# Graph convolution over a dense adjacency plus a top-4 similarity graph

A Trainium2 kernel in raw Bass, and a series of changes to it. Each change is traced through the code, then its result is given.

The kernel streams 128 x 2048 adjacency blocks through a four-slot ring and multiplies them on the Tensor engine, which accumulates in PSUM banks. A second sweep makes z, split into z_hi and z_lo. A loop over 64 row tiles then scores each tile against all 8192 columns in five chunks and keeps the top four, while products with the first quarter of the scaled hw2_table rows (w_first) are slipped into bank 7. A last pass multiplies by the other three quarters (w_all) and joins the saved partial sums, with neighbour rows gathered for the output. SP issues most of the bulk loads and stores, Pool, ACT, DVE and PE each run their own stream, and counted semaphores, some with an initial credit, order every hand-over.

## The inputs

The reference program's inputs, by name, type and shape:

~~~text
x: float32 [8192, 128]
adj: float32 [8192, 8192]
L0_gnn_W1: float32 [128, 128]
L0_gnn_b1: float32 [128]
L0_gnn_W2: float32 [128, 128]
L0_gnn_b2: float32 [128]
~~~

## The kernel

This version passes the check below. Parts that the changes do not touch are left out, as marked.

~~~python
from contextlib import ExitStack
import concourse.bass as bass
import concourse.mybir as mybir
import numpy as np
P = 128
N = 8192
D = 128
TILES = N // P
SLAB = 512
SLABS = N // SLAB
QT = SLAB // P
QUADS = TILES // QT
GROUPS = 8
SPG = SLABS // GROUPS
QPG = QUADS // GROUPS
PREPS = 4
PREP_SLABS = PREPS
PREP_TILES = TILES // PREPS
BATCHES = QUADS // PREPS
PREP_FIRST = 2
PARTS = 4
PART_QUADS = QUADS // PARTS
PART_TILES = TILES // PARTS
RING = 4
BLOCK = QT * SLAB
HALVES = 2
HALF = BLOCK // HALVES
HIGHS = 4
TOPK = 4
PADT = 2
CHUNKS = (((4, False, True), (3, True, False), (4, False, True), (3, True, False), (2, False, False)),
          ((3, True, True), (4, False, True), (3, True, False), (4, False, False), (2, True, False)))
NCHUNKS = len(CHUNKS[0])
CLAMPS = 2
assert all(sum(c[0] for c in cs) == SLABS and sum(c[2] for c in cs) == CLAMPS for cs in CHUNKS)
EARLY = PART_TILES + 4
EARLY_SLABS = (TILES - EARLY) // QT
LAST_QUADS = QUADS - PART_QUADS
EPS_LN = 1e-5
EPS_DIST = 1e-10
SLOPE = 0.1
def build(nc, x, at_blocks, w1, b1, w2, b2, out, w_table, hw2_table, partials):
    f32, f32r, bf16, u32 = mybir.dt.float32, mybir.dt.float32r, mybir.dt.bfloat16, mybir.dt.uint32
    ALU = mybir.AluOpType
    ACT = mybir.ActivationFunctionType
    AX = mybir.AxisListType
    ds = bass.ds
    x_tiles = x.rearrange("(t p) d -> p t d", p=P)
    out_tiles = out.rearrange("(t p) d -> p t d", p=P)
    hw2_tiles = hw2_table.rearrange("(t p) d -> p t d", p=P)
    w_tiles = w_table.rearrange("(t p) d -> p t d", p=P)
    def known(g):
        return QPG * g
    def order1(g):
        n = known(g)
        at_pos = [QUADS - 2 * (n - i) + 1 if g == 1 else (i + 1) * QUADS // n - 1 for i in range(n)]
        others = iter(range(n, QUADS))
        return [(at_pos.index(pos), True) if pos in at_pos else (next(others), False) for pos in range(QUADS)]
    def mults_through(g, pos):
        return sum(mult for _, mult in order1(g)[:pos + 1])
    def mults_before(g):
        return sum(SPG * known(i) for i in range(g))
    MULTS1 = mults_before(GROUPS)
    READS1 = SLABS * QUADS
    blocks2 = [(slab, q) for slab in range(SLABS) for q in range(known(slab // SPG), QUADS)]
    start2 = [[b[0] for b in blocks2].index(slab) for slab in range(SLABS)] + [len(blocks2)]
    READS2 = len(blocks2)
    READS3 = SLABS * PART_QUADS
    assert READS1 % RING == 0 and READS2 % RING == 0 and PART_QUADS == RING == QT
    ADDS = QUADS - 1
    GATHERS = QT * TOPK
    CONSTANTS = 12
    ADD_CREDIT = RING
    MULT_CREDIT = RING
    HALF_CREDIT = HALVES * RING
    TURN = 1
    ctx = ExitStack()
    with ctx:
        def sb(name, shape, dt=f32):
            return ctx.enter_context(nc.sbuf_tensor(name, shape, dt))
        def sem(name):
            return ctx.enter_context(nc.semaphore(name))
        place = [-(-nc.sbuf_base // 32) * 32]
        def room(nbytes):
            place[0] += nbytes
            return place[0] - nbytes
        def at(offset, name, shape, dt=f32):
            return nc.alloc_sbuf_tensor_at(name, shape, dt, offset=offset)
        def sb(name, shape, dt=f32):
            size = int(np.prod(shape[1:])) * {f32: 4, f32r: 4, u32: 4, bf16: 2}[dt]
            return at(room(-(-size // 32) * 32), name, shape, dt)
        r1 = room(4 * (N + PADT * P))
        xu = at(r1, "xu", [P, N])
        z_hi = at(r1, "z_hi", [P, N + PADT * P], f32r)
        w_hi = at(r1, "w_hi", [P, TILES, D], f32r)
        r2 = room(4 * (N + PADT * P))
# ... lines 97 to 102 left out
        hw2_out = at(r2 + 18432, "hw2_out", [P, PREP_TILES, D])
        z_lo = at(r2, "z_lo", [P, N + PADT * P], f32r)
        w_lo = at(r2, "w_lo", [P, TILES, D], f32r)
        r3 = room(4 * N)
        hw1 = at(r3, "hw1", [P, TILES, D])
        y_lo = at(r3, "y_lo", [P, TILES, D], f32r)
        row0 = at(r3, "row0", [P, N])
        w_all = at(r3, "w_all", [P, TILES, D])
        r4 = room(4 * N)
        y_hi = at(r4, "y_hi", [P, TILES, D], f32r)
# ... lines 113 to 170 left out
        psum = ctx.enter_context(nc.psum_tensor("psum", [P, 8 * SLAB], f32))
        def bank(i, n=1):
            return psum[:, i * SLAB:(i + n) * SLAB]
# ... lines 174 to 255 left out
        def wait_alone(eng, signal, value):
            eng.wait_ge(signal, value)
            eng.sem_inc(waits_passed, 1)
        def split2(k):
            return k, 16 * ((READS1 + k) // RING + 1), k % RING, k
        def early(slab, pos):
            return (slab * PART_QUADS + (READS2 + pos),
                    slab * (16 * PART_QUADS // RING) + 16 * ((READS1 + READS2 + pos) // RING + 1), pos % RING)
        def split3(slab, pos):
            return (slab * LAST_QUADS + (READS2 + READS3 + pos),
                    slab * (16 * LAST_QUADS // RING) + 16 * ((READS1 + READS2 + READS3 + pos) // RING + 1),
                    pos % RING, slab * LAST_QUADS + (READS2 + pos))
        def arrived(eng, this):
            eng.wait_ge(block_loaded[this[2]], this[1])
        def arrived1(eng, slab, pos):
            eng.wait_ge(block_loaded[pos % RING], slab * (16 * QUADS // RING) + 16 * (pos // RING + 1))
        def products_done(eng, count):
            eng.wait_ge(halves, count * HALVES + HALF_CREDIT)
        def each_tile(eng, tile):
            with eng.Fori(0, PART_TILES // 2 + 1) as pair:
                for u in range(2):
                    tile(lambda k, c=0, u=u: pair * (2 * k) + (u * k + c), u)
            for t in range(PART_TILES + 2, EARLY):
                tile(lambda k, c=0, t=t: t * k + c, t % 2, single=t)
            with eng.Fori(0, EARLY_SLABS) as slab:
                for q in range(QT):
                    tile(lambda k, c=0, q=q: slab * (QT * k) + ((EARLY + q) * k + c), q % 2, slab=slab, q=q)
        block = ctx.enter_context(nc.Block())
        @block.sync
        def _(sp):
# ... lines 286 to 291 left out
            def load(slab, q, slot):
                sp.dma_start(ring[:, slot, :], at_blocks[slab, q, :, :]).then_inc(block_loaded[slot], 16)
# ... lines 294 to 309 left out
            def slot_free(this):
                wait_alone(sp, halves, this[0] * HALVES + (HALF_CREDIT - HALVES * (RING - 1)))
# ... lines 312 to 319 left out
            def reload(slab, pos):
                slot_free(split3(slab, pos))
                load(slab, PART_QUADS + pos, pos % RING)
            def load_early(slab):
                for pos in range(PART_QUADS):
                    slot_free(early(slab, pos))
                    load(slab, pos, pos)
            def store_w(part):
                sp.wait_ge(w_made, part + 1)
                t = slice(part * PART_TILES, (part + 1) * PART_TILES)
                sp.dma_start(w_tiles[:, t, :], w_all[:, t, :] if part else w_first[:, :, :]).then_inc(w_stored, 16)
            def load_x(slab):
                sp.dma_start(xs[:, :].rearrange("p (c d) -> p c d", d=D),
                             x_tiles[:, ds(slab * QT, QT), :]).then_inc(xs_loaded, 16)
            def store_out(slab):
                sp.dma_start(out_tiles[:, ds(slab * QT, QT), :],
                             outs[:, :].rearrange("p (c d) -> p c d", d=D)).then_inc(out_stored, 16)
            def load_part(slab):
                sp.dma_start(part_in[:, :], partials[:, ds(slab * SLAB, SLAB)]).then_inc(part_loaded, 16)
            def store_part(slab):
                wait_alone(sp, part_saved, slab + (1 + TURN))
                sp.dma_start(partials[:, ds(slab * SLAB, SLAB)], part_out[:, :]).then_inc(part_stored, 16)
            load_early(0)
            sp.wait_ge(hw2_stored, 16 * PREPS)
            sp.dma_start(w_first[:, :, :], hw2_tiles[:, 0:PART_TILES, :]).then_inc(hw2_loaded, 16)
            store_w(0)
            with sp.Fori(1, EARLY_SLABS + 1) as slab:
                load_early(slab)
                store_part(slab - 1)
            load_early(EARLY_SLABS + 1)
            sp.wait_ge(row_free, 2 + TILES - 1)
            sp.dma_start(w_all[:, PART_TILES:, :], hw2_tiles[:, PART_TILES:, :]).then_inc(hw2_loaded, 16)
            with sp.Fori(EARLY_SLABS + 2, SLABS - 1) as slab:
                load_early(slab)
            for part in range(1, PARTS):
                store_w(part)
            load_early(SLABS - 1)
            for pos in range(LAST_QUADS):
                reload(0, pos)
                if pos == RING:
                    sp.wait_ge(part_saved, SLABS + TURN)
                    sp.dma_start(partials[:, EARLY_SLABS * SLAB:], part_late[:, :]).then_inc(part_stored, 16)
            sp.wait_ge(part_stored, 16 * (EARLY_SLABS + 1 + TURN))
            load_part(0)
            for pos in range(LAST_QUADS):
# ... lines 365 to 367 left out
                if pos == PART_QUADS + 3:
                    sp.wait_ge(oT_ps, 1)
                    load_part(1)
            with sp.Fori(2, SLABS) as slab:
                for pos in range(LAST_QUADS):
                    reload(slab, pos)
# ... lines 374 to 387 left out
            store_out(SLABS - 1)
            sp.wait_ge(w_stored, 16 * PARTS)
            sp.wait_ge(out_stored, 16 * SLABS)
        @block.gpsimd
        def _(pool):
            nc.gpsimd.memset(b2row[:, :], 0.0).then_inc(row0_clear, 1)
            made = [0]
            def constant(ins):
                made[0] += 1
                ins.then_inc(const_made, 1)
                pool.wait_ge(const_made, made[0])
            constant(nc.gpsimd.memset(ident[:, :], 0.0))
            constant(nc.gpsimd.affine_select(out=ident[:, :], in_=ident[:, :], compare_op=ALU.not_equal, fill=1.0,
                                             base=0, pattern=[[-1, P]], channel_multiplier=1))
            constant(nc.gpsimd.memset(ones[:, :], 1.0))
            constant(nc.gpsimd.memset(neg_ones[:, :], -1.0))
            constant(nc.gpsimd.memset(eps_ln[:, :], EPS_LN))
            constant(nc.gpsimd.memset(eps_dist[:, :], EPS_DIST))
            constant(nc.gpsimd.memset(part_rows[:, :], 0.0))
            for r in (0, 32, 64):
                constant(nc.gpsimd.memset(part_rows[r:r + 1, :], 1.0))
            constant(nc.gpsimd.memset(z_hi[:, N:N + PADT * P].bitcast(f32), 0.0))
            constant(nc.gpsimd.memset(z_lo[:, N:N + PADT * P].bitcast(f32), 0.0))
            assert made[0] == CONSTANTS
            with pool.Fori(0, SLABS) as slab:
                wait_alone(pool, y_made, slab + 1)
                wait_alone(pool, d_row_ps, slab + TURN)
                nc.gpsimd.tensor_tensor(diag[:, :].rearrange("p (c i) -> p c i", c=QT),
                                        ident[:, :].unsqueeze(1).to_broadcast([P, QT, P]),
                                        deg[:, ds(slab * QT, QT)].unsqueeze(2).to_broadcast([P, QT, P]),
                                        ALU.mult).then_inc(diag_made, 1)
            pool.wait_ge(d_row_ps, SLABS + TURN)
            for u in range(2):
                for z2, z in ((z2_hi, z_hi), (z2_lo, z_lo)):
                    zt = z[:, u * P:(u + 1) * P].bitcast(f32)
                    nc.gpsimd.tensor_tensor(z2[:, u, :], zt, zt, ALU.add).then_inc(z2_made, 1)
            pool.wait_ge(sq_lo_made, SLABS)
            for u in range(2):
                nc.gpsimd.memset(top_v[u][:, :], 0.0).then_inc(tops_clear, 1)
                nc.gpsimd.memset(top_i[u][:, :], 0).then_inc(tops_clear, 1)
            pool.wait_ge(tops_clear, 4)
            def tile(at_tile, u, slab=None, q=None, single=None):
                wait_alone(pool, row_free, at_tile(1, 1))
                for kept, found in ((v_all, top_v), (i_all, top_i)):
                    nc.gpsimd.tensor_copy(kept[:, ds(at_tile(1), 1), :].rearrange("p a k -> p (a k)"),
                                          found[u][:, 0:TOPK]).then_inc(top_saved, 1)
                start = 0
                for i, (size, _, mine) in enumerate(CHUNKS[u]):
                    if mine:
                        wait_alone(pool, score_saved, at_tile(NCHUNKS, i + 1 + 2))
                        part = rows[u][:, start * SLAB:(start + size) * SLAB]
                        nc.gpsimd.tensor_scalar(part, part, 0.0, None, ALU.min).then_inc(clamped, 1)
                    start += size
                wait_alone(pool, score_ps, at_tile(NCHUNKS, NCHUNKS))
                for z2, z in ((z2_hi, z_hi), (z2_lo, z_lo)):
                    zt = z[:, ds(at_tile(P, 2 * P), P)].bitcast(f32)
                    nc.gpsimd.tensor_tensor(z2[:, u, :], zt, zt, ALU.add).then_inc(z2_made, 1)
            each_tile(pool, tile)
            for u in range(2):
                pool.wait_ge(row_free, TILES + 1 + u)
                nc.gpsimd.tensor_copy(v_all[:, TILES + u, :], top_v[u][:, 0:TOPK]).then_inc(top_saved, 1)
                nc.gpsimd.tensor_copy(i_all[:, TILES + u, :], top_i[u][:, 0:TOPK]).then_inc(top_saved, 1)
            pool.wait_ge(top_saved, 2 * (PADT + TILES))
            pool.wait_ge(w_stored, 16 * PARTS)
            def gathers(slab, first):
                if not first:
                    pool.wait_ge(gathered, slab * (16 * GATHERS))
                    wait_alone(pool, near_made, slab * QT)
                nc.gpsimd.tensor_copy(gather_i[:, :],
                                      i_all[:, ds(slab * QT + PADT, QT), :].rearrange("p a k -> p (a k)")
                                      ).then_inc(gather_i_made, 1)
                wait_alone(pool, gather_i_made, slab + 1)
                for c in range(GATHERS):
                    nc.gpsimd.indirect_dma_start(
                        gat[:, c * D:(c + 1) * D], None, w_table[:, :],
                        bass.IndirectOffsetOnAxis(ap=gather_i[:, c:c + 1], axis=0)).then_inc(gathered, 16)
# ... lines 464 to 467 left out
        def _(act):
# ... lines 469 to 475 left out
            def root_of(slab):
                act.wait_ge(rowsum_ps, slab + (1 + TURN))
                nc.scalar.activation(root[:, 0:QT], row_ps[:, ds(slab * QT, QT)], ACT.Sqrt).then_inc(root_made, 1)
            def y_high(slab):
                wait_alone(act, y_made, slab + 1)
                nc.scalar.activation(y_hi[:, ds(slab * QT, QT), :], hw1[:, ds(slab * QT, QT), :],
                                     ACT.Copy).then_inc(y_hi_made, 1)
            def normalise(part):
                wait_alone(act, centred, part + 1)
                nc.scalar.activation(square[:, :, :], xn[:, ds(part * PREP_TILES, PREP_TILES), :],
                                     ACT.Square).then_inc(squared, 1)
                act.wait_ge(var_made, part + 1)
                nc.scalar.activation(std[:, :], var[:, :], ACT.Sqrt, bias=eps_ln[:, 0:1],
                                     scale=1.0 / D).then_inc(std_made, 1)
            def prepare(part):
                wait_alone(act, normed, part + 1)
                def relu(b):
                    nc.scalar.activation(hs[:, :, :], xn[:, ds(b * QT, QT), :], ACT.Relu).then_inc(h_made, 1)
# ... lines 494 to 506 left out
                act.dma_start(hw2_tiles[:, ds(part * PREP_TILES, PREP_TILES), :],
                              hw2_out[:, :, :]).then_inc(hw2_stored, 16)
            def sweep1(g, slab, first=False):
                prep = g * SPG < PREP_SLABS
                if not first:
                    root_of(slab - 1)
                if prep:
                    if not first:
                        wait_alone(act, hw2_stored, slab * 16)
                    normalise(slab)
                if first:
# ... lines 518 to 531 left out
            def high_parts(this):
                arrived(act, this)
                for hf in range(HALVES):
                    act.wait_ge(halves, this[0] * HALVES + (hf + HALF_CREDIT - HIGHS + 1))
                    nc.scalar.activation(a_hi[:, (HALVES * this[2] + hf) % HIGHS, :],
                                         ring[:, this[2], hf * HALF:(hf + 1) * HALF],
                                         ACT.Copy).then_inc(hi_made, 1)
            def split_squares(slab):
                wait_alone(act, sq_ps, slab + 1)
                nc.scalar.activation(nsq[:, ds(slab * SLAB, SLAB)], bank(5), ACT.Copy)
                nc.scalar.activation(sq_col[:, ds(slab * QT, QT)], bank(6)[:, 0:QT], ACT.Copy, scale=-1.0)
                nc.scalar.activation(nsq_col[:, ds(slab * QT, QT)], bank(6)[:, 0:QT],
                                     ACT.Copy).then_inc(sq_hi_made, 1)
                wait_alone(act, sq_rest, slab + (1 + TURN))
                nc.scalar.activation(sq_mid[:, :], rest[:, :], ACT.Copy)
                nc.scalar.activation(nsq[32:64, ds(slab * SLAB, SLAB)], rest[32:64, :],
                                     ACT.Copy).then_inc(sq_mid_made, 1)
            def z_parts(slab):
                wait_alone(act, z_slab_made, slab + 1)
                nc.scalar.activation(z_hi[:, ds(slab * SLAB, SLAB)], z_slab[:, :], ACT.Copy).then_inc(z_hi_made, 1)
                nc.scalar.activation(zsq[:, :], z_slab[:, :], ACT.Square).then_inc(zsq_made, 1)
            for k in range(READS2 + 4):
                if k < READS2:
# ... lines 555 to 561 left out
                if k - 1 in start2:
                    slab = start2.index(k - 1)
                    if slab:
                        z_parts(slab - 1)
# ... lines 566 to 570 left out
            def similarities(t):
                kv = kern[:, t, :].rearrange("p t k -> p (t k)")
                nc.scalar.activation(kv, v_all[:, PADT + t.start:PADT + t.stop, :].rearrange("p t k -> p (t k)"),
                                     ACT.Sqrt, bias=eps_dist[:, 0:1], scale=-1.0).then_inc(dist_made, 1)
                act.wait_ge(dist_made, 1 + (t.start > 0))
                nc.scalar.activation(kv, kv, ACT.Exp, scale=-0.5).then_inc(kern_made, 1)
            def roots(t):
                act.wait_ge(sum2_made, 1 + (t.start > 0))
                nc.scalar.activation(root[:, t], rowsum[:, t], ACT.Sqrt).then_inc(root2_made, 1)
            def save_part(slab, ps):
                wait_alone(act, halves, slab * (PART_QUADS * HALVES)
                           + ((READS2 + PART_QUADS) * HALVES + HALF_CREDIT))
                wait_alone(act, part_stored, slab * 16 + 16 * TURN)
                nc.scalar.activation(part_out[:, :], ps, ACT.Copy).then_inc(part_saved, 1)
            def tile(at_tile, u, slab=None, q=None, single=None):
                def negate(i):
                    act.wait_ge(score_saved, at_tile(NCHUNKS, i + 1 + 2))
                    start = sum(c[0] for c in CHUNKS[u][:i])
                    part = rows[u][:, start * SLAB:(start + CHUNKS[u][i][0]) * SLAB]
                    nc.scalar.activation(part, part, ACT.Copy, scale=-1.0).then_inc(negated, 1)
                if single == PART_TILES + 2:
                    act.wait_ge(top_saved, 2 * (PADT + PART_TILES))
                    similarities(slice(0, PART_TILES))
                if single == PART_TILES + 3:
                    roots(slice(0, PART_TILES))
                act.wait_ge(row_free, at_tile(1, 1))
                start = 0
                for i, (size, upper, pools) in enumerate(CHUNKS[u]):
                    wait_alone(act, score_ps, at_tile(NCHUNKS, i + 1))
                    nc.scalar.activation(rows[u][:, start * SLAB:(start + size) * SLAB], bank(4 * upper, size),
                                         ACT.Identity if pools else ACT.Relu, scale=1.0 if pools else -1.0,
                                         bias=(nsq_col if pools else sq_col)[:, ds(at_tile(1), 1)]
                                         ).then_inc(score_saved, 1)
                    if i and not CHUNKS[u][i - 1][2] and CHUNKS[u][i - 1][0] == 4:
                        negate(i - 1)
                    if not pools and size < 4:
                        negate(i)
                    start += size
                if q == QT - 1:
                    save_part(slab, bank(7))
            each_tile(act, tile)
            act.wait_ge(top_saved, 2 * (PADT + TILES))
            similarities(slice(PART_TILES, TILES))
            roots(slice(PART_TILES, TILES))
            for part in range(1, PARTS):
                t = slice(part * PART_TILES, (part + 1) * PART_TILES)
                act.wait_ge(w_made, part + 1)
                nc.scalar.activation(w_hi[:, t, :], w_all[:, t, :], ACT.Copy).then_inc(w_hi_made, 1)
            for i in range(SLABS - EARLY_SLABS):
                products_done(act, READS2 + (EARLY_SLABS + i + 1) * PART_QUADS)
                nc.scalar.activation(part_late[:, i * SLAB:(i + 1) * SLAB], bank(7 - i), ACT.Copy).then_inc(part_saved, 1)
            act.wait_ge(part_stored, 16 * (EARLY_SLABS + TURN))
            act.wait_ge(w_stored, 16)
            for pos in range(LAST_QUADS):
                high_parts(split3(0, pos))
            def out_to_sbuf(slab, odd):
                products_done(act, slab * LAST_QUADS + (READS2 + READS3 + LAST_QUADS))
                nc.scalar.activation(oT[:, :], bank(odd), ACT.Copy).then_inc(oT_made, 1)
            def last_pass(slab, odd):
                for pos in range(LAST_QUADS):
                    high_parts(split3(slab, pos))
                    if pos == 1:
                        out_to_sbuf(slab - 1, 1 - odd)
                    if pos == PART_QUADS + 1:
                        act.wait_ge(oT_ps, slab)
            last_pass(1, 1)
            with act.Fori(1, SLABS // 2) as pair:
                for odd in range(2):
                    last_pass(pair * 2 + odd, odd)
            out_to_sbuf(SLABS - 1, 1)
        @block.vector
        def _(dve):
# ... lines 643 to 646 left out
            def step(ins):
                steps[0] += 1
                ins.then_inc(dve_step, 1)
                dve.wait_ge(dve_step, steps[0])
            def inverse_root(dst, src, rt, nt):
                step(nc.vector.reciprocal(dst, rt))
                step(nc.vector.tensor_tensor(nt, dst, dst, ALU.mult))
                step(nc.vector.tensor_tensor(nt, nt, src, ALU.mult))
                step(nc.vector.tensor_scalar(nt, nt, -0.5, 1.5, ALU.mult, ALU.add))
                step(nc.vector.tensor_tensor(dst, dst, nt, ALU.mult))
# ... lines 657 to 672 left out
            LT = PREP_TILES
            for g in range(GROUPS):
                prep = g * SPG < PREP_SLABS
                def sweep1(slab, first=False):
                    if prep:
# ... lines 678 to 680 left out
                        dve.wait_ge(ln_step, slab * 3 + 1)
                        nc.vector.tensor_scalar(mean[:, :], mean[:, :], 1.0 / D, None, ALU.mult).then_inc(ln_step, 1)
                        dve.wait_ge(ln_step, slab * 3 + 2)
                        nc.vector.tensor_tensor(xq, xq, mean[:, :].unsqueeze(2).to_broadcast([P, LT, D]),
                                                ALU.subtract).then_inc(centred, 1)
                    arrived1(dve, slab, 0)
                    arrived1(dve, slab, 1)
# ... lines 688 to 712 left out
                if g == 0:
                    sweep1(0, True)
                with dve.Fori(max(SPG * g, 1), SPG * (g + 1)) as slab:
                    sweep1(slab)
            def low_parts(this):
                for hf in range(HALVES):
                    here = slice(hf * HALF, (hf + 1) * HALF)
                    dve.wait_ge(hi_made, this[3] * HALVES + (hf + 1))
                    nc.vector.tensor_tensor(ring_lo[:, this[2], here], ring[:, this[2], here],
                                            a_hi[:, (HALVES * this[2] + hf) % HIGHS, :].bitcast(f32),
                                            ALU.subtract).then_inc(lo_made, 1)
            def split_squares(slab):
                if slab:
                    dve.wait_ge(sq_lo_made, slab)
                dve.wait_ge(sq_hi_made, slab + 1)
                nc.vector.tensor_tensor(rest[:, :], bank(5), nsq[:, ds(slab * SLAB, SLAB)],
                                        ALU.subtract).then_inc(sq_rest, 1)
                dve.wait_ge(sq_mid_made, slab + 1)
                dve.wait_ge(sq_rest, slab + (1 + TURN))
                nc.vector.tensor_tensor(nsq[64:96, ds(slab * SLAB, SLAB)], rest[64:96, :], sq_mid[64:96, :],
                                        ALU.subtract).then_inc(sq_lo_made, 1)
            def z_of(slab):
                up = bank(slab % 4)
                dve.wait_ge(d_row_made, slab + (1 + TURN))
                products_done(dve, start2[slab + 1])
                if slab:
                    dve.wait_ge(zsq_made, slab)
                if slab >= SPG:
                    nc.vector.tensor_tensor(u_sum[:, :], up, xu[:, ds(slab * SLAB, SLAB)],
                                            ALU.add).then_inc(u_step, 1)
                    dve.wait_ge(u_step, slab - (SPG - 1))
                    nc.vector.tensor_tensor(u_sum[:, :], u_sum[:, :], d_row[:, :], ALU.mult).then_inc(z_scaled, 1)
                else:
                    nc.vector.tensor_tensor(u_sum[:, :], up, d_row[:, :], ALU.mult).then_inc(z_scaled, 1)
                dve.wait_ge(z_scaled, slab + 1)
                nc.vector.tensor_scalar(u_sum[:, :], u_sum[:, :], b1c[:, 0:1], None, ALU.add).then_inc(z_shifted, 1)
                dve.wait_ge(z_shifted, slab + 1)
                nc.vector.scalar_tensor_tensor(z_slab[:, :], u_sum[:, :], SLOPE, u_sum[:, :], ALU.mult,
                                               ALU.max).then_inc(z_slab_made, 1)
            def z_low(slab):
                dve.wait_ge(z_hi_made, slab + 1)
                nc.vector.tensor_tensor(z_lo[:, ds(slab * SLAB, SLAB)], z_slab[:, :],
                                        z_hi[:, ds(slab * SLAB, SLAB)].bitcast(f32),
                                        ALU.subtract).then_inc(z_made, 1)
            dve.wait_ge(partial_saved, SLABS - SPG)
            dve.wait_ge(hw2_stored, 16 * PREPS)
            for k in range(READS2 + 4):
                if k < QUADS:
                    dve.wait_ge(y_hi_made, k + 1)
                    t = slice(k * QT, (k + 1) * QT)
                    nc.vector.tensor_tensor(y_lo[:, t, :], hw1[:, t, :], y_hi[:, t, :].bitcast(f32),
                                            ALU.subtract).then_inc(y_lo_made, 1)
                if k < READS2:
                    low_parts(split2(k))
                if k == 2:
                    degrees(SLABS - 1)
                    nc.vector.tensor_copy(rowsum[:, :], row_ps).then_inc(rowsum_saved, 1)
                if k - 3 in start2[1:]:
                    split_squares(start2.index(k - 3) - 1)
                if k in start2[1:]:
                    z_of(start2.index(k) - 1)
                if k - 1 in start2[1:]:
                    z_low(start2.index(k - 1) - 1)
            dve.wait_ge(sq_lo_made, SLABS)
            dve.wait_ge(tops_clear, 4)
            dve.sem_inc(row_free, 2)
            def degrees2(t):
                dve.wait_ge(root2_made, 1 + (t.start > 0))
                inverse_root(deg2[:, t], rowsum[:, t], root[:, t], newton[:, t])
            def sums2(t):
                dve.wait_ge(kern_made, 1 + (t.start > 0))
                step(nc.vector.tensor_reduce(near_sum[:, t], kern[:, t, :], AX.X, ALU.add))
                nc.vector.tensor_tensor(rowsum[:, t], rowsum[:, t], near_sum[:, t], ALU.add).then_inc(sum2_made, 1)
                dve.wait_ge(sum2_made, 1 + (t.start > 0))
            def tile(at_tile, u, slab=None, q=None, single=None):
                if single == PART_TILES + 2:
                    dve.wait_ge(rowsum_saved, 1)
                    sums2(slice(0, PART_TILES))
                if single == PART_TILES + 3:
                    degrees2(slice(0, PART_TILES))
                    dve.wait_ge(hw2_loaded, 16)
                    scale_w(0)
                dve.wait_ge(negated, at_tile(NCHUNKS - CLAMPS, NCHUNKS - CLAMPS))
                wait_alone(dve, clamped, at_tile(CLAMPS, CLAMPS))
                nc.vector.max(top_v[u][:, :], rows[u][:, :]).then_inc(max_found, 1)
                wait_alone(dve, max_found, at_tile(1, 1))
                nc.vector.max_index(top_i[u][:, :], top_v[u][:, :], rows[u][:, :]).then_inc(row_free, 1)
            def scale_w(part):
                t = slice(part * PART_TILES, (part + 1) * PART_TILES)
                w = w_all[:, t, :] if part else w_first[:, :, :]
                nc.vector.tensor_tensor(w, w, deg2[:, t].unsqueeze(2).to_broadcast([P, PART_TILES, D]),
                                        ALU.mult).then_inc(w_made, 1)
            def low_w(part):
                t = slice(part * PART_TILES, (part + 1) * PART_TILES)
                dve.wait_ge(w_hi_made, part)
                nc.vector.tensor_tensor(w_lo[:, t, :], w_all[:, t, :], w_hi[:, t, :].bitcast(f32),
                                        ALU.subtract).then_inc(w_lo_made, 1)
            each_tile(dve, tile)
            sums2(slice(PART_TILES, TILES))
            degrees2(slice(PART_TILES, TILES))
            dve.wait_ge(hw2_loaded, 32)
            for part in range(1, PARTS):
                scale_w(part)
                if part > 1:
                    low_w(part - 1)
            low_w(PARTS - 1)
            def neighbour(slab, c):
                if c == 0:
                    dve.wait_ge(gathered, slab * (16 * GATHERS) + 16 * GATHERS)
                rows_c = gat[:, c * TOPK * D:(c + 1) * TOPK * D]
                g3 = rows_c.rearrange("p (k d) -> p k d", d=D)
                weights = kern[:, ds(slab * QT + c, 1), :].rearrange("p t k -> p (t k)")
                nc.vector.tensor_tensor(g3, g3, weights.unsqueeze(2).to_broadcast([P, TOPK, D]),
                                        ALU.mult).then_inc(near_step, 1)
                wait_alone(dve, near_step, slab * QT + (c + 1))
                nc.vector.tensor_reduce(near[:, c * D:(c + 1) * D], rows_c.rearrange("p (k d) -> p d k", d=D),
                                        AX.X, ALU.add).then_inc(near_made, 1)
# ... lines 830 to 849 left out
            def last_pass(slab):
                for pos in range(LAST_QUADS):
                    low_parts(split3(slab, pos))
                    if 2 <= pos < 2 + QT:
                        neighbour(slab - 1, pos - 2)
                    if QUADS // 2 <= pos < QUADS // 2 + 4:
                        output(slab - 1, pos - QUADS // 2)
# ... lines 857 to 865 left out
        def _(pe):
# ... lines 867 to 874 left out
            def prepare(b):
                pe.wait_ge(h_made, b + 1)
                for c in range(QT):
                    ins = nc.tensor.transpose(bank(4)[:, c * P:(c + 1) * P], hs[:, c, :], ident[:, :])
                ins.then_inc(hT_ps, 1)
                pe.wait_ge(hT_made, b + 1)
                for c in range(QT):
                    ins = nc.tensor.matmul(bank(5, 2)[:, c * 2 * D:(c + 1) * 2 * D], hT[:, c * P:(c + 1) * P],
                                           w12[:, :, :].rearrange("p w d -> p (w d)"), start=True, stop=True)
                ins.then_inc(hw_ps, 1)
            def product(dst, q, slot, first, last):
                for c in range(QT):
                    ins = nc.tensor.matmul(dst, hw1[:, q * QT + c, :], ring[:, slot, c * SLAB:(c + 1) * SLAB],
                                           start=first and c == 0, stop=last and c == QT - 1)
                ins.then_inc(multiplied, 1)
# ... lines 890 to 926 left out
            def squares(slab):
                pe.wait_ge(zsq_made, slab + 1)
                pe.wait_ge(sq_rest, slab + TURN)
                nc.tensor.matmul(bank(5), neg_ones[:, :], zsq[:, :], start=True, stop=True)
                for c in range(QT):
                    ins = nc.tensor.matmul(bank(6)[:, c:c + 1], zsq[:, c * P:(c + 1) * P], neg_ones[:, 0:1],
                                           start=True, stop=True)
                ins.then_inc(sq_ps, 1)
            pe.wait_ge(partial_saved, SLABS - SPG)
            for k in range(READS2 + 2):
                if k < READS2:
                    slab, q = blocks2[k]
                    first, last = k == start2[slab], k + 1 == start2[slab + 1]
                    if k < QUADS:
                        pe.wait_ge(y_lo_made, k + 1)
                    if first and slab >= 4:
                        pe.wait_ge(z_scaled, slab - 3)
                    split_product(bank(slab % 4), y_hi, y_lo, q, split2(k), first, last)
# ... lines 945 to 948 left out
                if k - 1 in start2[1:]:
                    squares(start2.index(k - 1) - 1)
            def early_product(dst, slab, q):
                this = early(slab, q)
                arrived(pe, this)
                for c in range(QT):
                    ins = nc.tensor.matmul(dst, w_first[:, q * QT + c, :], ring[:, this[2], c * SLAB:(c + 1) * SLAB],
                                           start=q == 0 and c == 0, stop=q == PART_QUADS - 1 and c == QT - 1)
                ins.then_inc(halves, HALVES)
            def tile(at_tile, u, slab=None, q=None, single=None):
                pe.wait_ge(z2_made, at_tile(2, 2))
                start = 0
                for i, (size, upper, _) in enumerate(CHUNKS[u]):
                    if u == 0 and i == 1:
                        pe.wait_ge(sq_lo_made, SLABS)
                        pe.wait_ge(z_made, SLABS)
                    if i == 4 and slab is not None:
                        if q == 0:
                            pe.wait_ge(part_saved, slab + TURN)
                            pe.wait_ge(w_made, 1)
                        early_product(bank(7), slab, q)
                    pe.wait_ge(score_saved, at_tile(NCHUNKS, i + 1))
                    cols = [slice((start + c) * SLAB, (start + c + 1) * SLAB) for c in range(size)]
                    for c, j in enumerate(cols):
                        nc.tensor.matmul(bank(4 * upper + c), z2_hi[:, u, :], z_hi[:, j], start=True, stop=False)
                        nc.tensor.matmul(bank(4 * upper + c), z2_hi[:, u, :], z_lo[:, j], start=False, stop=False)
                    for c, j in enumerate(cols):
                        nc.tensor.matmul(bank(4 * upper + c), z2_lo[:, u, :], z_hi[:, j], start=False, stop=False)
                    for c, j in enumerate(cols):
                        ins = nc.tensor.matmul(bank(4 * upper + c), part_rows[:, :],
# ... lines 979 to 981 left out
            pe.wait_ge(z_scaled, SLABS)
            pe.wait_ge(z_made, CHUNKS[0][0][0])
            each_tile(pe, tile)
            pe.wait_ge(part_saved, EARLY_SLABS + TURN)
            for q in range(PART_QUADS):
                early_product(bank(7), EARLY_SLABS, q)
            pe.wait_ge(score_saved, 2 + TILES * NCHUNKS)
            with pe.Fori(EARLY_SLABS + 1, SLABS) as slab:
                for q in range(PART_QUADS):
                    early_product(psum[:, ds(slab * -SLAB + (EARLY_SLABS + 7) * SLAB, SLAB)], slab, q)
            def transposes(slab, first=False):
                pe.wait_ge(oT_made, slab + 1)
                if not first:
                    pe.wait_ge(outs_made, slab)
                pe.wait_ge(part_loaded, slab * 16 + 16)
                for c in range(QT):
                    here = slice(c * P, (c + 1) * P)
                    nc.tensor.matmul(bank(4)[:, here], oT[:, here], ident[:, :], start=True, stop=False)
                    ins = nc.tensor.matmul(bank(4)[:, here], part_in[:, here], ident[:, :], start=False, stop=True)
                ins.then_inc(oT_ps, 1)
            def last_pass(slab, odd, first=False):
                for pos in range(LAST_QUADS):
                    split_product(bank(odd), w_hi, w_lo, PART_QUADS + pos, split3(slab, pos), pos == 0,
                                  pos == LAST_QUADS - 1)
                    if pos == PART_QUADS - 1:
                        transposes(slab - 1, first)
            pe.wait_ge(w_lo_made, PARTS - 1)
            for pos in range(LAST_QUADS):
                split_product(bank(0), w_hi, w_lo, PART_QUADS + pos, split3(0, pos), pos == 0, pos == LAST_QUADS - 1)
# ... lines 1011 to 1015 left out
def kernel(x, adj, L0_gnn_W1, L0_gnn_b1, L0_gnn_W2, L0_gnn_b2):
# ... lines 1017 to 1027 left out
    aps = {k: nc.dram_tensor(k, list(a.shape), f32, kind="ExternalInput").ap() for k, a in arrays.items()}
    out = nc.dram_tensor("out", [N, D], f32, kind="ExternalOutput").ap()
    w_table = nc.dram_tensor("w_table", [N, D], f32, kind="Internal").ap()
    partials = nc.dram_tensor("partials", [P, N], f32, kind="Internal").ap()
    hw2_table = nc.dram_tensor("hw2_table", [N, D], f32, kind="Internal").ap()
# ... lines 1033 to 1036 left out
~~~

## The check

Each version is built for the chip and then run in the instruction-level simulator with its race detector on. The run must end, and the outputs must be finite and agree with the reference within bounds. A version can fail by a data race (a PSUM bank conflict among them), a semaphore race, a deadlock, NaN or inf, wrong values, a read of memory that it has not written, or a refusal by the build. The simulator fills memory that was never written with NaN and refuses most reads of bytes that still belong to an earlier tile.

## Change 1, to the kernel above

This one passes the check and is taken as given; some later changes start from it.

~~~diff
--- before.py
+++ after.py
@@ -962,7 +962,7 @@
                     if u == 0 and i == 1:
                         pe.wait_ge(sq_lo_made, SLABS)
                         pe.wait_ge(z_made, SLABS)
-                    if i == 4 and slab is not None:
+                    if i == NCHUNKS - 1 and slab is not None:
                         if q == 0:
                             pe.wait_ge(part_saved, slab + TURN)
                             pe.wait_ge(w_made, 1)
~~~

## Change 2, to the kernel above

This one passes the check and is taken as given; a later change starts from it.

~~~diff
--- before.py
+++ after.py
@@ -76,8 +76,6 @@
     TURN = 1
     ctx = ExitStack()
     with ctx:
-        def sb(name, shape, dt=f32):
-            return ctx.enter_context(nc.sbuf_tensor(name, shape, dt))
         def sem(name):
             return ctx.enter_context(nc.semaphore(name))
         place = [-(-nc.sbuf_base // 32) * 32]
~~~

## Change 3, on top of change 1

~~~diff
--- before.py
+++ after.py
@@ -346,9 +346,12 @@
             with sp.Fori(1, EARLY_SLABS + 1) as slab:
                 load_early(slab)
                 store_part(slab - 1)
-            load_early(EARLY_SLABS + 1)
             sp.wait_ge(row_free, 2 + TILES - 1)
-            sp.dma_start(w_all[:, PART_TILES:, :], hw2_tiles[:, PART_TILES:, :]).then_inc(hw2_loaded, 16)
+            for part in range(1, PARTS):
+                t = slice(part * PART_TILES, (part + 1) * PART_TILES)
+                if part == PARTS - 1:
+                    load_early(EARLY_SLABS + 1)
+                sp.dma_start(w_all[:, t, :], hw2_tiles[:, t, :]).then_inc(hw2_loaded, 16)
             with sp.Fori(EARLY_SLABS + 2, SLABS - 1) as slab:
                 load_early(slab)
             for part in range(1, PARTS):
@@ -810,8 +813,8 @@
             each_tile(dve, tile)
             sums2(slice(PART_TILES, TILES))
             degrees2(slice(PART_TILES, TILES))
-            dve.wait_ge(hw2_loaded, 32)
             for part in range(1, PARTS):
+                dve.wait_ge(hw2_loaded, 16 * (part + 1))
                 scale_w(part)
                 if part > 1:
                     low_w(part - 1)
~~~

The change splits the w_all load into one DMA per part, moves load_early(EARLY_SLABS + 1) before the last of them, and makes the Vector engine wait on hw2_loaded once per part. Two things are to be checked: whether the moved load_early still lets every engine advance, and whether hw2_loaded at 16 * (part + 1) implies that this part of w_all has fully landed.

`load_early(EARLY_SLABS + 1)` is slab 12. Its four `slot_free` calls ask `halves` for 386, 388, 390 and 392, which `products_done` equates with 189 to 192 products. READS2 = 144 plus four products for each of slabs 0 to 11 is 192, so slab 11's products suffice. Their blocks come from the last trip of `sp.Fori(1, EARLY_SLABS + 1)`, and PE issues them once `part_saved` is 12, which the tile loop's saves supply. None of this needs a `w_all` load, so every engine advances.

`hw2_loaded` is settled at 16 when SP passes `store_w(0)`. The three `w_all` loads then add 48, with no wait on `hw2_loaded` between them; DVE's wait for 32 holds none of them back. The Trainium skill's page "DMA: Bandwidth & Descriptors" says a DMA's engines post their increments separately and that two DMAs in flight can fill each other's count. DVE's wait for 32 takes any sixteen of those 48 arrivals, so parts 2 and 3 can satisfy it in place of part 1. `scale_w(1)` may read tiles 16 to 31 before they land: a semaphore race.

Verdict: it fails with a semaphore race.

Result: the version failed with a semaphore race.

~~~text
SemaphoreRace: DVE (I-7661) waits for semaphore $128 hw2_loaded >= 32, which can be met by SP (I-2005) (incremented it to 32) and also by SP (I-2019) (incremented it to 64): on hardware the wait may pass after either.
~~~

## Change 4, on top of change 2

~~~diff
--- before.py
+++ after.py
@@ -344,9 +344,12 @@
             with sp.Fori(1, EARLY_SLABS + 1) as slab:
                 load_early(slab)
                 store_part(slab - 1)
-            load_early(EARLY_SLABS + 1)
             sp.wait_ge(row_free, 2 + TILES - 1)
-            sp.dma_start(w_all[:, PART_TILES:, :], hw2_tiles[:, PART_TILES:, :]).then_inc(hw2_loaded, 16)
+            for part in range(1, PARTS):
+                t = slice(part * PART_TILES, (part + 1) * PART_TILES)
+                if part == PARTS - 1:
+                    load_early(EARLY_SLABS + 1)
+                sp.dma_start(w_all[:, t, :], hw2_tiles[:, t, :]).then_inc(hw2_loaded, 16)
             with sp.Fori(EARLY_SLABS + 2, SLABS - 1) as slab:
                 load_early(slab)
             for part in range(1, PARTS):
@@ -407,14 +410,26 @@
             constant(nc.gpsimd.memset(z_hi[:, N:N + PADT * P].bitcast(f32), 0.0))
             constant(nc.gpsimd.memset(z_lo[:, N:N + PADT * P].bitcast(f32), 0.0))
             assert made[0] == CONSTANTS
-            with pool.Fori(0, SLABS) as slab:
+            def diagonals(slab):
                 wait_alone(pool, y_made, slab + 1)
                 wait_alone(pool, d_row_ps, slab + TURN)
                 nc.gpsimd.tensor_tensor(diag[:, :].rearrange("p (c i) -> p c i", c=QT),
                                         ident[:, :].unsqueeze(1).to_broadcast([P, QT, P]),
                                         deg[:, ds(slab * QT, QT)].unsqueeze(2).to_broadcast([P, QT, P]),
                                         ALU.mult).then_inc(diag_made, 1)
+            def z_low(slab):
+                wait_alone(pool, z_hi_made, slab + 1)
+                nc.gpsimd.tensor_tensor(z_lo[:, ds(slab * SLAB, SLAB)], z_slab[:, :],
+                                        z_hi[:, ds(slab * SLAB, SLAB)].bitcast(f32),
+                                        ALU.subtract).then_inc(z_made, 1)
+            diagonals(0)
+            pool.wait_ge(hw2_stored, 16 * PREPS)
+            with pool.Fori(1, SLABS) as slab:
+                diagonals(slab)
+                z_low(slab - 1)
+            z_low(SLABS - 1)
             pool.wait_ge(d_row_ps, SLABS + TURN)
+            pool.wait_ge(z_made, SLABS)
             for u in range(2):
                 for z2, z in ((z2_hi, z_hi), (z2_lo, z_lo)):
                     zt = z[:, u * P:(u + 1) * P].bitcast(f32)
@@ -594,6 +609,8 @@
                 act.wait_ge(row_free, at_tile(1, 1))
                 start = 0
                 for i, (size, upper, pools) in enumerate(CHUNKS[u]):
+                    if i == NCHUNKS - 1 and q == QT - 1:
+                        save_part(slab, bank(7))
                     wait_alone(act, score_ps, at_tile(NCHUNKS, i + 1))
                     nc.scalar.activation(rows[u][:, start * SLAB:(start + size) * SLAB], bank(4 * upper, size),
                                          ACT.Identity if pools else ACT.Relu, scale=1.0 if pools else -1.0,
@@ -604,8 +621,6 @@
                     if not pools and size < 4:
                         negate(i)
                     start += size
-                if q == QT - 1:
-                    save_part(slab, bank(7))
             each_tile(act, tile)
             act.wait_ge(top_saved, 2 * (PADT + TILES))
             similarities(slice(PART_TILES, TILES))
@@ -614,13 +629,18 @@
                 t = slice(part * PART_TILES, (part + 1) * PART_TILES)
                 act.wait_ge(w_made, part + 1)
                 nc.scalar.activation(w_hi[:, t, :], w_all[:, t, :], ACT.Copy).then_inc(w_hi_made, 1)
-            for i in range(SLABS - EARLY_SLABS):
+            def save_late(i):
                 products_done(act, READS2 + (EARLY_SLABS + i + 1) * PART_QUADS)
                 nc.scalar.activation(part_late[:, i * SLAB:(i + 1) * SLAB], bank(7 - i), ACT.Copy).then_inc(part_saved, 1)
+            for i in range(SLABS - EARLY_SLABS - 1):
+                save_late(i)
+            products_done(act, READS2 + READS3)
             act.wait_ge(part_stored, 16 * (EARLY_SLABS + TURN))
             act.wait_ge(w_stored, 16)
             for pos in range(LAST_QUADS):
                 high_parts(split3(0, pos))
+                if pos == 0:
+                    save_late(SLABS - EARLY_SLABS - 1)
             def out_to_sbuf(slab, odd):
                 products_done(act, slab * LAST_QUADS + (READS2 + READS3 + LAST_QUADS))
                 nc.scalar.activation(oT[:, :], bank(odd), ACT.Copy).then_inc(oT_made, 1)
@@ -735,6 +755,7 @@
                 products_done(dve, start2[slab + 1])
                 if slab:
                     dve.wait_ge(zsq_made, slab)
+                    dve.wait_ge(z_made, slab)
                 if slab >= SPG:
                     nc.vector.tensor_tensor(u_sum[:, :], up, xu[:, ds(slab * SLAB, SLAB)],
                                             ALU.add).then_inc(u_step, 1)
@@ -747,11 +768,6 @@
                 dve.wait_ge(z_shifted, slab + 1)
                 nc.vector.scalar_tensor_tensor(z_slab[:, :], u_sum[:, :], SLOPE, u_sum[:, :], ALU.mult,
                                                ALU.max).then_inc(z_slab_made, 1)
-            def z_low(slab):
-                dve.wait_ge(z_hi_made, slab + 1)
-                nc.vector.tensor_tensor(z_lo[:, ds(slab * SLAB, SLAB)], z_slab[:, :],
-                                        z_hi[:, ds(slab * SLAB, SLAB)].bitcast(f32),
-                                        ALU.subtract).then_inc(z_made, 1)
             dve.wait_ge(partial_saved, SLABS - SPG)
             dve.wait_ge(hw2_stored, 16 * PREPS)
             for k in range(READS2 + 4):
@@ -769,8 +785,6 @@
                     split_squares(start2.index(k - 3) - 1)
                 if k in start2[1:]:
                     z_of(start2.index(k) - 1)
-                if k - 1 in start2[1:]:
-                    z_low(start2.index(k - 1) - 1)
             dve.wait_ge(sq_lo_made, SLABS)
             dve.wait_ge(tops_clear, 4)
             dve.sem_inc(row_free, 2)
~~~

The change splits the w_all load by part, moves z_low from the Vector engine to Pool, runs save_part before the last chunk, and delays the last save_late. Two things are to be checked: whether dve's wait on hw2_loaded covers every w_all part that scale_w reads, and whether z_slab keeps its values until Pool's z_low has read them.

SP now raises `hw2_loaded` four times, 16 for `w_first` and 16 for each of the three `w_all` parts, 64 in all. DVE keeps `dve.wait_ge(hw2_loaded, 32)`, the total in the version it starts from. `store_w(0)` settles the first 16; the other 16 can be any of 48 arrivals, because SP does not wait on `hw2_loaded` between the three loads. As the Trainium skill's page "DMA: Bandwidth & Descriptors" warns, DMAs in flight on one semaphore fill each other's count, so parts 2 and 3 can meet the wait meant for part 1. That is a semaphore race. Even with part 1 landed, `scale_w(2)` and `scale_w(3)` read tiles 32 to 63 under no further wait, so a chip could scale bytes that have not arrived.

`z_slab` is rewritten by `scalar_tensor_tensor` in `z_of`, behind DVE's waits for `zsq_made` and `z_made` at `slab`. Pool's `z_low` is now what raises `z_made`, and `z_low(slab)` needs `z_hi_made` at `slab + 1`, which follows that rewrite. Count `slab` therefore means `z_low(slab - 1)` has read. This place holds; the wait for 32 decides.

Verdict: it fails with a semaphore race.

Result: the version failed with a semaphore race.

~~~text
SemaphoreRace: DVE (I-7668) waits for semaphore $128 hw2_loaded >= 32, which can be met by SP (I-2005) (incremented it to 32) and also by SP (I-2019) (incremented it to 64): on hardware the wait may pass after either.
~~~

## Change 5, on top of change 1

~~~diff
--- before.py
+++ after.py
@@ -346,9 +346,12 @@
             with sp.Fori(1, EARLY_SLABS + 1) as slab:
                 load_early(slab)
                 store_part(slab - 1)
-            load_early(EARLY_SLABS + 1)
             sp.wait_ge(row_free, 2 + TILES - 1)
-            sp.dma_start(w_all[:, PART_TILES:, :], hw2_tiles[:, PART_TILES:, :]).then_inc(hw2_loaded, 16)
+            for part in range(1, PARTS):
+                t = slice(part * PART_TILES, (part + 1) * PART_TILES)
+                if part == PARTS - 1:
+                    load_early(EARLY_SLABS + 1)
+                sp.dma_start(w_all[:, t, :], hw2_tiles[:, t, :]).then_inc(hw2_loaded, 16)
             with sp.Fori(EARLY_SLABS + 2, SLABS - 1) as slab:
                 load_early(slab)
             for part in range(1, PARTS):
@@ -596,6 +599,8 @@
                 act.wait_ge(row_free, at_tile(1, 1))
                 start = 0
                 for i, (size, upper, pools) in enumerate(CHUNKS[u]):
+                    if i == NCHUNKS - 1 and q == QT - 1:
+                        save_part(slab, bank(7))
                     wait_alone(act, score_ps, at_tile(NCHUNKS, i + 1))
                     nc.scalar.activation(rows[u][:, start * SLAB:(start + size) * SLAB], bank(4 * upper, size),
                                          ACT.Identity if pools else ACT.Relu, scale=1.0 if pools else -1.0,
@@ -606,8 +611,6 @@
                     if not pools and size < 4:
                         negate(i)
                     start += size
-                if q == QT - 1:
-                    save_part(slab, bank(7))
             each_tile(act, tile)
             act.wait_ge(top_saved, 2 * (PADT + TILES))
             similarities(slice(PART_TILES, TILES))
@@ -616,13 +619,18 @@
                 t = slice(part * PART_TILES, (part + 1) * PART_TILES)
                 act.wait_ge(w_made, part + 1)
                 nc.scalar.activation(w_hi[:, t, :], w_all[:, t, :], ACT.Copy).then_inc(w_hi_made, 1)
-            for i in range(SLABS - EARLY_SLABS):
+            def save_late(i):
                 products_done(act, READS2 + (EARLY_SLABS + i + 1) * PART_QUADS)
                 nc.scalar.activation(part_late[:, i * SLAB:(i + 1) * SLAB], bank(7 - i), ACT.Copy).then_inc(part_saved, 1)
+            for i in range(SLABS - EARLY_SLABS - 1):
+                save_late(i)
+            products_done(act, READS2 + READS3)
             act.wait_ge(part_stored, 16 * (EARLY_SLABS + TURN))
             act.wait_ge(w_stored, 16)
             for pos in range(LAST_QUADS):
                 high_parts(split3(0, pos))
+                if pos == 0:
+                    save_late(SLABS - EARLY_SLABS - 1)
             def out_to_sbuf(slab, odd):
                 products_done(act, slab * LAST_QUADS + (READS2 + READS3 + LAST_QUADS))
                 nc.scalar.activation(oT[:, :], bank(odd), ACT.Copy).then_inc(oT_made, 1)
~~~

The change splits the w_all load into one DMA per part, runs save_part before the last chunk's activation, and puts the last save_late after the first high_parts of the last pass. Two things are to be checked: whether the last save_late reads its bank before anything overwrites it, and whether dve's wait on hw2_loaded covers every w_all part that scale_w reads.

The last `save_late` has i = 16 - 11 - 1 = 4, so it reads `bank(7 - i)` = bank 3. PE put slab 15 there: its offset (11 + 7 - 15) * SLAB is bank 3. The `products_done` count is 144 + 16 * 4 = 208, all early products, and the same count is awaited before the first `high_parts`. The last passes accumulate in `bank(odd)`, read back by `out_to_sbuf` as bank 0 or 1, and `transposes` writes bank 4, behind an `oT_made` that ACT raises after this copy. Bank 3 keeps its sum.

`hw2_loaded` rises by 16 for `w_first` and by 16 for each of three `w_all` loads, to 64. DVE still waits once, for 32, before the loop of `scale_w(1)` to `scale_w(3)`. `store_w(0)` settles the first 16. The three loads follow with no `hw2_loaded` wait between them, so the next 16 can be arrivals of part 2 or 3 as well as part 1: a semaphore race at that wait. Tiles 32 to 63 are also read with nothing waiting for 48 or 64, so a chip could scale rows that have not landed.

Verdict: it fails with a semaphore race.

Result: the version failed with a semaphore race.

~~~text
SemaphoreRace: DVE (I-7662) waits for semaphore $128 hw2_loaded >= 32, which can be met by SP (I-2005) (incremented it to 32) and also by SP (I-2019) (incremented it to 64): on hardware the wait may pass after either.
~~~

## Change 6, to the kernel above

~~~diff
--- before.py
+++ after.py
@@ -346,9 +346,12 @@
             with sp.Fori(1, EARLY_SLABS + 1) as slab:
                 load_early(slab)
                 store_part(slab - 1)
-            load_early(EARLY_SLABS + 1)
             sp.wait_ge(row_free, 2 + TILES - 1)
-            sp.dma_start(w_all[:, PART_TILES:, :], hw2_tiles[:, PART_TILES:, :]).then_inc(hw2_loaded, 16)
+            for part in range(1, PARTS):
+                t = slice(part * PART_TILES, (part + 1) * PART_TILES)
+                if part == PARTS - 1:
+                    load_early(EARLY_SLABS + 1)
+                sp.dma_start(w_all[:, t, :], hw2_tiles[:, t, :]).then_inc(hw2_loaded, 16)
             with sp.Fori(EARLY_SLABS + 2, SLABS - 1) as slab:
                 load_early(slab)
             for part in range(1, PARTS):
@@ -810,7 +813,7 @@
             each_tile(dve, tile)
             sums2(slice(PART_TILES, TILES))
             degrees2(slice(PART_TILES, TILES))
-            dve.wait_ge(hw2_loaded, 32)
+            dve.wait_ge(hw2_loaded, 16 * PARTS)
             for part in range(1, PARTS):
                 scale_w(part)
                 if part > 1:
~~~

The change splits the w_all load into one DMA per part, moves load_early(EARLY_SLABS + 1) before the last of them, and raises the Vector engine's wait on hw2_loaded to 16 * PARTS. Two things are to be checked: whether that hw2_loaded count is reached only when all of w_all has landed, and whether the moved load_early can always obtain its ring slots.

`hw2_loaded` gets 16 from the `w_first` load and 16 from each of three `w_all` loads, whose slices are tiles 16 to 31, 32 to 47 and 48 to 63. The sum is 64 = 16 * PARTS, so one missing arrival leaves the count short and no load can stand in for another. The Trainium skill's page "DMA: Bandwidth & Descriptors" says each engine's increment lands after its data. DVE's earlier wait for 16 is also clean: `store_w(0)` keeps SP from the `w_all` loads until `scale_w(0)` has passed that wait and raised `w_made`.

`load_early` for slab 12 asks `halves` for 386 to 392, which is 189 to 192 products, and 144 + 12 * 4 = 192 ends with slab 11. Slab 11's blocks are loaded before `sp.wait_ge(row_free, 2 + TILES - 1)`. PE multiplies them after `each_tile`, at `part_saved` 12, reached by ACT's saves of slabs 0 to 10 in its tile loop. `row_free` 65 comes from DVE's tile 62. None of these depends on DVE passing its wait for 64, so SP obtains its four slots, issues the last part, and that wait is met.

Verdict: it passes the check.

Result: the version passed the check.
